# A change to a kernel

A Trainium2 kernel in Tile. Each change is traced through the code before it is run; then its result is given, and at the end why.

## The inputs

The reference program's inputs, by name, type and shape:

~~~text
x: float32 [4, 512, 128]
ctx_1024: float32 [4, 32, 128]
mask_1_bf0: bool [1]
L0_attn_Wq: float32 [128, 1024]
L0_attn_Wk: float32 [128, 1024]
L0_attn_Wv: float32 [128, 1024]
L0_attn_Wg: float32 [128, 1024]
L0_attn_Wa: float32 [128, 16]
L0_attn_ba: float32 [16]
L0_attn_Wo: float32 [1024, 128]
L0_attn_gn_w: float32 [1024]
L0_attn_gn_b: float32 [1024]
L0_xattn_W1: float32 [128, 128]
L0_xattn_b1: float32 [128]
L0_xattn_W2: float32 [128, 128]
L0_xattn_b2: float32 [128]
L0_xattn_W3: float32 [128, 128]
L0_ffn_Wqkv: float32 [6, 128, 3072]
L0_ffn_q_scale: float32 [6, 64]
L0_ffn_k_scale: float32 [6, 64]
L0_ffn_Wo: float32 [6, 1024, 128]
L0_ffn_ln_g: float32 [6, 128]
L0_ffn_ln_b: float32 [6, 128]
L0_ffn_W1: float32 [6, 128, 682]
L0_ffn_b1: float32 [6, 682]
L0_ffn_W2: float32 [6, 341, 128]
L0_ffn_b2: float32 [6, 128]
~~~

## The kernel

This version passes the check below. Parts that the changes do not touch are left out, as marked.

~~~python
from contextlib import ExitStack
from types import SimpleNamespace
import numpy as np
import concourse.bass as bass
import concourse.tile as tile
from concourse import mybir
from concourse.masks import make_identity
F32 = mybir.dt.float32
FR = mybir.dt.float32r
BF = mybir.dt.bfloat16
AF = mybir.ActivationFunctionType
ALU = mybir.AluOpType
AX = mybir.AxisListType
PSUM = bass.MemoryType.PSUM
P = 128
B, S, D = 4, 512, 128
NT = S // P
H, DH = 16, 64
SK = 32
BK = B * SK
DFF = 341
FW = 114
FC = (0, 114, 227)
# ... lines 24 to 27 left out
def tslice(t):
    return slice(t * P, (t + 1) * P)
class Base:
# ... lines 31 to 35 left out
        self.wp = pool("wp", 2)
# ... lines 37 to 48 left out
    def mm(self, name):
        return self.psm.tile([P, 512], F32, tag="mm", name=name)
    def tr(self, name):
        return self.pst.tile([P, 512], F32, tag="tr", name=name)
    def so(self, name):
        return self.pso.tile([P, 512], F32, tag="so", name=name)
    def f(self, name):
        return self.psf.tile([P, 512], F32, tag="f", name=name)
    def split(self, hi, lo, src):
        self.nc.scalar.copy(hi, src)
        self.nc.vector.tensor_tensor(out=lo, in0=src, in1=hi, op=ALU.subtract)
    def mm3(self, out, lhs, rhs, start=True, stop=True):
        nc, (lh, ll), (rh, rl) = self.nc, lhs, rhs
        nc.tensor.matmul(out, lhsT=lh, rhs=rh, start=start, stop=False)
        nc.tensor.matmul(out, lhsT=lh, rhs=rl, start=False, stop=False)
        nc.tensor.matmul(out, lhsT=ll, rhs=rh, start=False, stop=stop)
    def raw(self, name):
        return self.wp.tile([P, 768], F32, tag="raw", name=name)
    def load_split(self, src, shape, tags, name, raw=None, eng=None):
        nc = self.nc
        n = int(np.prod(shape[1:]))
        view = (lambda z: z) if len(shape) == 2 else (lambda z: z.rearrange("p (c m) -> p c m", c=shape[1]))
        hi, lo = (view(self.wp.tile([P, n], FR, tag=t, name=name + s)) for t, s in zip(tags, "hl"))
        raw = view((raw or self.raw)(name + "r")[:, :n])
        nc.sync.dma_start(out=raw, in_=src)
        nc.scalar.copy(hi, raw)
        (eng or nc.gpsimd).tensor_tensor(out=lo, in0=raw, in1=hi, op=ALU.subtract)
        return hi, lo
    def transpose4(self, bank, blocks):
        for t, blk in enumerate(blocks):
            self.nc.tensor.transpose(bank[: blk.shape[1], tslice(t)], blk, self.ident)
# ... lines 80 to 84 left out
    def norm_tok(self, src, name, bank, nt=NT):
        nc = self.nc
        pt = bank(name + "pt")
        self.transpose4(pt, [src[:, tslice(t)] for t in range(nt)])
        st = self.wk.tile([P, NT, 6], F32, tag="lnst", name=name + "st")
# ... lines 90 to 108 left out
    def to_chan(self, tn, name, bank):
        nt = tn.shape[1]
# ... lines 111 to 113 left out
    def store(self, b, tn, t0=0):
# ... lines 115 to 119 left out
class Front:
    def __init__(self, k, stages):
        self.k, self.stages, self.tanh = k, stages, None
# ... lines 123 to 127 left out
        self.W = {}
# ... lines 129 to 135 left out
        ba = ap.tile([P, H], F32, tag="ba", name="ba", bufs=1)
        nc.sync.dma_start(out=ba, in_=a["L0_attn_ba"].unsqueeze(0).broadcast_to([P, H]))
        self.wa, self.ba = wa, ba
        nsel = ap.tile([48, H], F32, tag="nsel", name="nsel", bufs=1)
        nc.sync.dma_start(out=nsel, in_=a["c_nsel"])
        self.nselb = ap.tile([48, H], BF, tag="nselb", name="nselb", bufs=1)
        nc.vector.tensor_copy(self.nselb, nsel)
        self.nselp = ap.tile([48, H, 64], BF, tag="nselp", name="nselp", bufs=1)
        nc.vector.tensor_copy(self.nselp, nsel.unsqueeze(2).to_broadcast([48, H, 64]))
        self.st = {}
        for _ in self.pre(0):
            pass
        for h2 in range(2):
            for n in "qkvg":
                src = a["L0_attn_W" + n][:, h2 * 512 : h2 * 512 + 512]
                if n == "g":
                    tg = (("wo", "wo"), ("w2", "tl"))[h2]
# ... lines 153 to 155 left out
                with k.tc.issue_after(first.ins):
                    self.W[n, h2] = k.load_split(src, [P, 512], tg, f"A{n}{h2}", self.stage, eng)
            if h2 == 0:
                for b in range(1, B):
                    self.load_x(b)
        self.wo = []
        for h2 in range(2):
            src = a["L0_attn_Wo"][h2 * 512 : h2 * 512 + 512].rearrange("(c p) m -> p c m", p=P)
            self.wo.append(k.load_split(src, [P, 4, P], ("w1h", "w1l"), f"Ao{h2}", self.stage))
# ... lines 165 to 168 left out
        nc.vector.tensor_scalar(out=gn, in0=gn, scalar1=0.5, scalar2=None, op0=ALU.mult)
        self.gn = gn
    def stage(self, name):
        return self.ap.tile([P, 512], F32, tag="raw", name=name, bufs=4)
    def load_x(self, b):
# ... lines 174 to 176 left out
        pt = k.tr(f"ptx{b}")
        k.transpose4(pt, [xt[:, t, :] for t in range(NT)])
        return (nc.vector.tensor_copy if b == 0 else nc.scalar.copy)(k.xT[:, b, :], pt)
    def pre(self, b):
        k, nc, ap = self.k, self.k.nc, self.ap
        nb = f"A{b}"
        st = self.st[b] = {}
        xh = k.wk.tile([P, S], FR, tag="yh", name="xh" + nb)
        xl = k.wk.tile([P, S], FR, tag="yl", name="xl" + nb)
        k.split(xh, xl, k.xT[:, b, :])
        st["x"] = (xh, xl)
        pz = k.tr("pz" + nb)[:, 0 : NT * H]
        for t in range(NT):
            nc.tensor.matmul(pz[:, t * H : (t + 1) * H], lhsT=k.xT[:, b, tslice(t)], rhs=self.wa, start=True, stop=True)
        z = ap.tile([P, NT, H], F32, tag="z", name="z" + nb, bufs=2)
        nc.vector.tensor_tensor(
            out=z,
            in0=pz.rearrange("p (t h) -> p t h", t=NT),
            in1=self.ba.unsqueeze(1).to_broadcast([P, NT, H]),
            op=ALU.add,
        )
        e = ap.tile([P, NT, H], F32, tag="e", name="e" + nb, bufs=2)
        nc.scalar.activation(e, z, AF.Abs)
        nc.scalar.activation(e, e, AF.Exp, scale=-1.0)
        nc.scalar.activation(e, e, AF.Ln, bias=1.0)
        sp = ap.tile([P, NT * H], F32, tag="sp", name="sp" + nb, bufs=2)
        nc.vector.scalar_tensor_tensor(
            out=sp.rearrange("p (t h) -> p t h", t=NT), in0=z, scalar=0.0, in1=e, op0=ALU.max, op1=ALU.add
        )
        yield 1
        pc = k.tr("pc" + nb)
        nc.tensor.matmul(pc[:, 0:64], lhsT=self.tri, rhs=sp, start=True, stop=True)
        nc.tensor.matmul(pc[:, 64:128], lhsT=self.ones, rhs=sp, start=True, stop=True)
        c = ap.tile([P, NT, H], F32, tag="c", name="c" + nb, bufs=2)
        nc.vector.tensor_copy(c, pc[:, 0:64].rearrange("p (t h) -> p t h", t=NT))
        negc = ap.tile([P, NT, H], F32, tag="negc", name="negc" + nb, bufs=2)
        nc.vector.tensor_scalar(out=negc, in0=c, scalar1=-1.0, scalar2=None, op0=ALU.mult)
        kd = ap.tile([P, NT, H], F32, tag="kd", name="kd" + nb, bufs=2)
        nc.vector.tensor_tensor(out=kd, in0=c, in1=pc[:, 64:128].rearrange("p (t h) -> p t h", t=NT), op=ALU.subtract)
        nc.scalar.activation(kd, kd, AF.Exp)
        cs = ap.tile([P, NT, 3, H], BF, tag="cs", name="cs" + nb, bufs=2)
        rr = ap.tile([P, NT, H], F32, tag="e", name="rr" + nb, bufs=2)
# ... lines 219 to 223 left out
        yield 1
        pct = k.pst.tile([P, 1024], BF, tag="tr", name="pct" + nb)[0:48, 0:S]
        for t in range(NT):
            nc.tensor.transpose(pct[:, tslice(t)], cs[:, t].rearrange("p s h -> p (s h)"), k.identb)
        cT = ap.tile([48, S], BF, tag="cT", name="cT" + nb, bufs=2)
        nc.vector.tensor_copy(cT, pct)
        st.update(negc=negc, kd=kd, cT=cT)
        yield 1
    def values(self, b, h2):
        k, nc, st = self.k, self.k.nc, self.st[b]
        v = self.ap.tile([P, NT, 512], F32, tag="v", name=f"v{b}{h2}")
        st["v", h2] = v
        xh, xl = st["x"]
        for t in range(NT):
            pv = k.mm(f"pvA{b}{h2}{t}")
            k.mm3(pv, (xh[:, tslice(t)], xl[:, tslice(t)]), self.W["v", h2])
            nc.scalar.copy(v[:, t, :], pv)
            yield 1
    PIECES = 12
    ORDER = (3, 2, 0, -1, 1, 2, 1, 1, -1, 1, 0, -1, 2, 3, 1)
    def pair(self, b, pr):
        k, nc, ap, aq, st = self.k, self.k.nc, self.ap, self.aq, self.st[b]
        h2, p = divmod(pr, 4)
        nm = f"A{b}{pr}"
        cT, negc, kd = st["cT"], st["negc"], st["kd"]
        qk = []
        for n in "qk":
            wh, wl = self.W[n, h2]
            pq = k.mm(f"p{n}j{nm}")
            k.mm3(pq, (wh[:, tslice(p)], wl[:, tslice(p)]), st["x"])
            th = aq.tile([P, S], F32, tag="th", name=f"th{n}{nm}", bufs=3)
            nc.scalar.activation(th, pq, AF.Tanh, scale=0.5)
            q = ap.tile([P, S], F32, tag=n, name=f"{n}{nm}", bufs=3)
            nc.vector.scalar_tensor_tensor(out=q, in0=th, scalar=1.0, in1=pq, op0=ALU.add, op1=ALU.mult)
            qk.append(q)
            yield 1
        q, kk = qk
        pe = k.mm(f"pe{nm}")
        sel = self.nselp[:, 2 * pr : 2 * pr + 2, :].rearrange("k e d -> k (e d)")
        nc.tensor.matmul(pe, lhsT=sel, rhs=cT, start=True, stop=True)
        eb = ap.tile([P, S], F32, tag="eb", name=f"eb{nm}", bufs=3)
        nc.scalar.activation(eb, pe, AF.Exp)
        qd = ap.tile([P, S], F32, tag="qd", name=f"qd{nm}", bufs=3)
        nc.gpsimd.tensor_tensor(out=qd, in0=q, in1=eb, op=ALU.mult)
        dks = []
        for e2 in range(2):
            h = 2 * pr + e2
            pd = k.mm(f"pd{nm}{e2}")
            nc.tensor.matmul(pd, lhsT=self.nselb[:, h : h + 1].to_broadcast([48, P]), rhs=cT, start=True, stop=True)
            dk = ap.tile([P, NT, P], F32, tag="dk", name=f"dk{nm}{e2}", bufs=4)
            for t in range(NT):
                nc.scalar.activation(dk[:, t, :], pd[:, tslice(t)], AF.Relu, bias=negc[:, t, h : h + 1], scale=-1.0)
            nc.scalar.activation(dk, dk, AF.Exp, scale=-1.0)
# ... lines 277 to 285 left out
            dks.append(dk)
            yield 1
        pk = k.tr(f"pk{nm}")
        for t in range(NT - 1):
            nc.tensor.transpose(pk[:, tslice(t)], kk[:, tslice(t)], k.ident)
        kt = ap.tile([P, NT - 1, 2, 64], F32, tag="kt", name=f"kt{nm}")
        nc.vector.tensor_tensor(
            out=kt,
            in0=pk[:, 0 : 3 * P].rearrange("p (t e d) -> p t e d", t=3, e=2),
            in1=kd[:, 0:3, 2 * pr : 2 * pr + 2].unsqueeze(3).to_broadcast([P, 3, 2, 64]),
            op=ALU.mult,
        )
        yield 1
        for e2 in range(2):
            rows = slice(e2 * 64, e2 * 64 + 64)
            ps = k.so(f"ps{nm}{e2}")
            for t in range(NT):
                nc.tensor.matmul(ps[:, tslice(t)], lhsT=kk[rows, tslice(t)], rhs=q[rows, tslice(t)], start=True, stop=True)
            nc.vector.tensor_tensor(out=dks[e2], in0=ps.rearrange("p (t i) -> p t i", t=NT), in1=dks[e2], op=ALU.mult)
            yield 1
        self.ensure("v", b, h2)
        v = st["v", h2]
        pu = k.tr(f"pu{nm}")
# ... lines 309 to 319 left out
        for t in range(1, NT - 1):
            nc.vector.scalar_tensor_tensor(
# ... lines 322 to 325 left out
                op0=ALU.mult,
                op1=ALU.add,
            )
        yield 1
        po = k.so(f"poA{nm}")
        for t in range(NT):
            for e2 in range(2):
                rows = slice(e2 * 64, e2 * 64 + 64)
                nc.tensor.matmul(
                    po[rows, tslice(t)],
# ... lines 336 to 340 left out
                if t > 0:
                    nc.tensor.matmul(po[rows, tslice(t)], lhsT=s[rows, t - 1, :], rhs=qd[rows, tslice(t)], start=False, stop=True)
        s6 = aq.tile([P, 6], F32, tag="s6", name=f"s6{nm}")
        nc.vector.bn_stats(out=s6, in_=po)
        gs = aq.tile([P, 8], F32, tag="gs", name="gs" + nm, bufs=3)
        mean, var, mh, u, sc, nb = (gs[:, j : j + 1] for j in range(6))
        nc.vector.bn_aggr(out=gs[:, 0:2], in_=s6)
        o = aq.tile([P, S], F32, tag="oS", name=f"oS{nm}", bufs=4)
        nc.scalar.copy(o, po)
        yield 1
        pg = k.tr("pgn" + nm)
# ... lines 352 to 354 left out
        nc.vector.scalar_tensor_tensor(out=u, in0=u, scalar=u, in1=var, op0=ALU.mult, op1=ALU.add)
        wh, wl = self.W["g", h2]
        pq = k.mm(f"pg{nm}")
        k.mm3(pq, (wh[:, tslice(p)], wl[:, tslice(p)]), st["x"])
        th = aq.tile([P, S], F32, tag="th", name=f"thg{nm}", bufs=3)
        self.tanh = nc.scalar.activation(th, pq, AF.Tanh, scale=0.5)
        yield 1
        pg2 = k.tr("pgn2" + nm)
        nc.tensor.matmul(pg2[:, 0:1], lhsT=self.blk, rhs=u, start=True, stop=True)
        nc.vector.tensor_scalar(out=sc, in0=pg2[:, 0:1], scalar1=16.0 * EPS, scalar2=None, op0=ALU.add)
        k.rsqrt(sc, sc)
        nc.vector.tensor_tensor(out=sc, in0=sc, in1=self.gn[:, 0, pr : pr + 1], op=ALU.mult)
        nc.vector.scalar_tensor_tensor(
            out=nb, in0=mh, scalar=sc, in1=self.gn[:, 1, pr : pr + 1], op0=ALU.mult, op1=ALU.subtract
        )
        nc.vector.tensor_scalar(out=o, in0=o, scalar1=sc, scalar2=nb, op0=ALU.mult, op1=ALU.subtract)
        nc.vector.scalar_tensor_tensor(out=o, in0=th, scalar=1.0, in1=o, op0=ALU.add, op1=ALU.mult)
        oh = aq.tile([P, S], FR, tag="oh", name=f"oh{nm}")
        ol = aq.tile([P, S], FR, tag="ol", name=f"ol{nm}")
        nc.scalar.copy(oh, o)
        nc.gpsimd.tensor_tensor(out=ol, in0=o, in1=oh, op=ALU.subtract)
        yield 1
        if pr == 0:
            st["acc"] = k.f(f"acc{b}")
        wh, wl = (w[:, p, :] for w in self.wo[h2])
        k.mm3(st["acc"], (wh, wl), (oh, ol), start=(pr == 0), stop=(pr == 7))
        yield 1
    def finish(self, b):
        k, nc = self.k, self.k.nc
        z = self.aq.tile([P, S], F32, tag="zz", name=f"zA{b}", bufs=1)
        nc.vector.tensor_tensor(out=z, in0=k.xT[:, b, :], in1=self.st[b]["acc"], op=ALU.add)
        yield 1
        tn = k.norm_tok(z, f"A{b}n", k.tr)
        yield 1
        nc.scalar.copy(k.xT[:, b, :], k.to_chan(tn, f"A{b}n", k.tr))
        yield 1
    def ensure(self, *key):
        for j, (kk, gen) in enumerate(self.aux):
            if kk == key:
                for _ in gen:
                    pass
                del self.aux[j]
                return
    def run_a(self, hook):
        units = [(b, pr) for b in range(B) for pr in range(8)]
        self.aux = aux = []
        order = self.ORDER
        live, cnt = [], []
        for i in range(len(units) + max(order)):
            if i == 0:
                for _ in self.values(0, 0):
                    pass
            if i == 1 and "B" in self.stages:
                aux.append((("B",), self.setup_b()))
            for o in order:
                if o < 0:
                    if aux and next(aux[0][1], None) is None:
                        aux.pop(0)
                    continue
                if not 0 <= i - o < len(units):
                    continue
                b, pr = units[i - o]
                if i - o == len(live):
                    if pr == 0:
                        self.ensure("pre", b)
                    live.append(self.pair(b, pr))
                    cnt.append(0)
                next(live[i - o])
                cnt[i - o] += 1
                if cnt[i - o] == 2:
                    if pr == 2:
                        aux.insert(0, (("v", b, 1), self.values(b, 1)))
                    if pr == 6 and b + 1 < B:
                        aux.insert(0, (("v", b + 1, 0), self.values(b + 1, 0)))
                    if pr == 4 and b + 1 < B:
                        aux.insert(0, (("pre", b + 1), self.pre(b + 1)))
                    if b == B - 1 and pr % 4 == 3:
                        hook(pr // 4)
                if cnt[i - o] == self.PIECES and pr == 7:
                    aux.append((("n", b), self.finish(b)))
                    if "B" in self.stages:
                        aux.append((("x", b), self.cross(b)))
        return [g for _, g in aux]
    def setup_b(self):
        k, nc, ap, a = self.k, self.k.nc, self.aq, self.k.a
        raw = k.raw("braw")[:, :512].rearrange("p (c m) -> p c m", c=4)
        nc.sync.dma_start(out=raw[:, 0, :], in_=a["ctx_1024"].rearrange("b k d -> (b k) d"))
        for j in range(3):
            nc.sync.dma_start(out=raw[:, 1 + j, :], in_=a[f"L0_xattn_W{j + 1}"])
        bb = ap.tile([P, 2], F32, tag="bbb", name="bbb", bufs=1)
        for j in range(2):
            nc.sync.dma_start(out=bb[:, j : j + 1], in_=a[f"L0_xattn_b{j + 1}"].unsqueeze(1))
        one = ap.tile([1, P], F32, tag="bone", name="bone", bufs=1)
        nc.gpsimd.memset(one, 1.0)
        pt = k.tr("Bpt")
        k.transpose4(pt, [raw[:, j, :] for j in (0, 2, 3)])
        yield 1
        T = ap.tile([P, 3, P], F32, tag="bT", name="bT", bufs=1)
        nc.scalar.copy(T, pt[:, 0 : 3 * P].rearrange("p (c n) -> p c n", c=3))
        ctxT, W2T, W3T = (T[:, j, :] for j in range(3))
        pk = k.tr("Bpk")
        nc.tensor.matmul(pk[:, 0:BK], lhsT=W2T, rhs=ctxT, start=True, stop=True)
        kT = ap.tile([P, BK], F32, tag="bkT", name="bkT", bufs=1)
        nc.vector.tensor_scalar(out=kT, in0=pk[:, 0:BK], scalar1=bb[:, 1:2], scalar2=None, op0=ALU.add)
        yield 1
        pm = k.tr("Bpm")
        nc.tensor.matmul(pm[:, 0:BK], lhsT=raw[:, 1, :], rhs=kT, start=True, stop=True)
        nc.tensor.matmul(pm[0:1, P : P + BK], lhsT=bb[:, 0:1], rhs=kT, start=True, stop=True)
        M = ap.tile([P, BK], F32, tag="bM", name="bM", bufs=1)
        nc.vector.tensor_copy(M, pm[:, 0:BK])
        br = ap.tile([1, BK], F32, tag="bbr", name="bbr", bufs=1)
        nc.vector.tensor_copy(br, pm[0:1, P : P + BK])
        yield 1
        pw = k.tr("Bpw")
        cw = ap.tile([SK, B, P], F32, tag="bcw", name="bcw", bufs=1)
        for b in range(B):
            nc.tensor.matmul(pw[0:SK, tslice(b)], lhsT=ctxT[:, b * SK : (b + 1) * SK], rhs=W3T, start=True, stop=True)
        nc.vector.tensor_copy(cw, pw[0:SK, 0 : B * P].rearrange("p (b n) -> p b n", b=B))
        self.bw = (M, br, cw, one)
        yield 1
    def cross(self, b):
        k, nc, ap = self.k, self.k.nc, self.aq
        M, br, cw, one = self.bw
        nm = f"B{b}"
        keys = slice(b * SK, (b + 1) * SK)
        pq = k.tr("pq" + nm)[:, 0 : NT * SK].rearrange("p (t k) -> p t k", t=NT)
        for t in range(NT):
            nc.tensor.matmul(pq[:, t, :], lhsT=k.xT[:, b, tslice(t)], rhs=M[:, keys], start=True, stop=False)
            nc.tensor.matmul(pq[:, t, :], lhsT=one, rhs=br[:, keys], start=False, stop=True)
        mx = ap.tile([P, NT], F32, tag="bmx", name="mx" + nm, bufs=2)
        nc.vector.tensor_reduce(out=mx, in_=pq, op=ALU.max, axis=AX.X)
        e = ap.tile([P, NT, SK], F32, tag="be", name="e" + nm, bufs=2)
        nc.vector.tensor_tensor(out=e, in0=pq, in1=mx.unsqueeze(2).to_broadcast([P, NT, SK]), op=ALU.subtract)
        nc.scalar.activation(e, e, AF.Exp, scale=1.0 / 32.0)
        su = ap.tile([P, NT], F32, tag="bsu", name="su" + nm, bufs=2)
        nc.vector.tensor_reduce(out=su, in_=e, op=ALU.add, axis=AX.X)
        nc.vector.reciprocal(su, su)
        nc.vector.tensor_tensor(out=e, in0=e, in1=su.unsqueeze(2).to_broadcast([P, NT, SK]), op=ALU.mult)
        yield 1
        pp = k.tr("pp" + nm)
        k.transpose4(pp, [e[:, t, :] for t in range(NT)])
        pT = ap.tile([P, S], F32, tag="zz", name="pT" + nm, bufs=1)[:SK]
        nc.scalar.copy(pT, pp[0:SK, :])
        yield 1
        py = k.mm("py" + nm)
        nc.tensor.matmul(py, lhsT=cw[:, b, :], rhs=pT, start=True, stop=True)
        z = ap.tile([P, S], F32, tag="zz", name="z" + nm, bufs=1)
        nc.vector.tensor_tensor(out=z, in0=k.xT[:, b, :], in1=py, op=ALU.add)
        yield 1
        tn = k.norm_tok(z, nm, k.tr)
        yield 1
        nc.scalar.copy(k.xT[:, b, :], k.to_chan(tn, nm, k.tr))
        yield 1
    def run(self, hook):
        if "A" in self.stages:
            return self.run_a(hook)
        hook(0)
        hook(1)
# ... lines 513 to 527 stand in the diff
        nc, a = k.nc, k.a
        self.X = ck.tile([P, B, S + 1], F32, tag="X", name="X", bufs=1)
        nc.gpsimd.memset(self.X[64:P, :, 0:1], 0.0)
        msk = k.raw("msk")[:, :128].rearrange("p (c m) -> p c m", c=2)
        nc.sync.dma_start(out=msk, in_=a["c_mask"])
# ... lines 533 to 543 stand in the diff
            with k.tc.issue_after(tanh.ins), k.tc.high_priority():
                nc.scalar.preload_act_table_set(LN_EXP)
    def put_x(self, b):
        nc, X, xT = self.k.nc, self.X, self.k.xT
        nc.vector.tensor_copy(X[0:64, b, 0:S], xT[0:64, b, :])
        nc.vector.tensor_copy(X[64:P, b, 1 : S + 1], xT[64:P, b, :])
# ... lines 550 to 564 stand in the diff
        for j, nm in ((0, "L0_ffn_q_scale"), (2, "L0_ffn_k_scale")):
            src = a[nm][l : l + 1, :]
            nc.sync.dma_start(out=sc[:, j, :], in_=src.broadcast_to([P, DH]))
            nc.sync.dma_start(out=sc[:, j + 1, 0:hf], in_=src[:, hf:DH].broadcast_to([P, hf]))
            nc.sync.dma_start(out=sc[:, j + 1, hf:DH], in_=src[:, 0:hf].broadcast_to([P, hf]))
        tl = self.wp.tile([P, 4, NT, DH], F32, tag="tl", name=f"tl{l}", bufs=2)
        for j in range(2):
            raw = self.k.raw(f"tb{l}{j}")[:, :512].rearrange("p (c t d) -> p c t d", c=2, t=NT)
            nc.sync.dma_start(out=raw, in_=a["c_tabs"][:, 2 * j : 2 * j + 2])
            for c in range(2):
                jj = 2 * j + c
                nc.gpsimd.tensor_tensor(
                    out=tl[:, jj], in0=raw[:, c], in1=sc[:, jj : jj + 1, :].to_broadcast([P, NT, DH]), op=ALU.mult
                )
        W["tl"] = tl
    def load_ffn(self, W, l):
        k, nc, a, wp = self.k, self.k.nc, self.k.a, self.wp
        bi = wp.tile([P, 9], F32, tag="bi", name=f"bi{l}", bufs=2)
        b1 = a["L0_ffn_b1"][l]
        cols = [g * DFF + c for g in range(2) for c in FC]
        for j, n0 in enumerate(cols):
            nc.sync.dma_start(out=bi[:FW, j : j + 1], in_=b1[n0 : n0 + FW].unsqueeze(1))
        for j, nm in ((6, "L0_ffn_b2"), (7, "L0_ffn_ln_g"), (8, "L0_ffn_ln_b")):
            nc.sync.dma_start(out=bi[:, j : j + 1], in_=a[nm][l].unsqueeze(1))
        n = 2 * DFF
        hi = wp.tile([P, n], FR, tag="w1h", name=f"w1h{l}", bufs=2)
        lo = wp.tile([P, n], FR, tag="w1l", name=f"w1l{l}", bufs=2)
        raw = k.raw(f"w1r{l}")[:, :n]
        nc.sync.dma_start(out=raw, in_=a["L0_ffn_W1"][l])
        pb = k.f(f"pb{l}")
        for j, n0 in enumerate(cols):
            nc.tensor.matmul(pb[:FW, j : j + 1], lhsT=raw[:, n0 : n0 + FW], rhs=bi[:, 8:9], start=True, stop=True)
        nc.vector.tensor_tensor(out=bi[:FW, 0:6], in0=bi[:FW, 0:6], in1=pb[:FW, 0:6], op=ALU.add)
        nc.scalar.mul(hi, raw, bi[:, 7:8])
        nc.vector.scalar_tensor_tensor(out=lo, in0=raw, scalar=bi[:, 7:8], in1=hi, op0=ALU.mult, op1=ALU.subtract)
        w2 = a["L0_ffn_W2"][l]
        w2t = wp.tile([P, 3, P], F32, tag="w2", name=f"w2{l}", bufs=2)[:FW]
        nc.sync.dma_start(out=w2t[:, 0:2], in_=w2[0 : 2 * FW].rearrange("(c p) m -> p c m", p=FW))
        nc.gpsimd.memset(w2t[0:1, 2], 0.0)
        nc.sync.dma_start(out=w2t[1:FW, 2], in_=w2[2 * FW : DFF])
        W.update(bi=bi, w1=(hi, lo), w2=w2t)
    def prep(self, l, b):
        k = self.k
        yh = k.wk.tile([P, S], FR, tag="yh", name=f"yh{l}{b}")
        yl = k.wk.tile([P, S], FR, tag="yl", name=f"yl{l}{b}")
        k.split(yh, yl, self.X[:, b, 0:S])
        return {"y": (yh, yl)}
    def unit(self, i, l, b, h2, t, W, bst):
        k, nc, ck = self.k, self.k.nc, self.ck
# ... lines 614 to 620 stand in the diff
        y = tuple(z[:, ts] for z in bst["y"])
        tl = W["tl"]
        n2 = ck.tile([P, 2, 8], F32, tag="n2", name=f"n2{nm}", bufs=3)
        rot = []
        for j, n in enumerate("qk"):
            ps = k.mm(f"p{n}{nm}")
            k.mm3(ps, y, W[n, h2])
            sq = ck.tile([P, 512], F32, tag="sq", name=f"sq{n}{nm}")
            nc.scalar.activation(sq, ps, AF.Square)
            psv = ps.rearrange("p (h d) -> p h d", d=DH)
            t1 = ck.tile([P, 8, DH], F32, tag="t1", name=f"t1{n}{nm}", bufs=6)
            nc.vector.tensor_tensor(
                out=t1, in0=psv, in1=tl[:, 2 * j, t : t + 1, :].to_broadcast([P, 8, DH]), op=ALU.mult
            )
            t2 = ck.tile([P, 8, DH], F32, tag="t2", name=f"t2{n}{nm}")
            tab = tl[:, 2 * j + 1, t : t + 1, :].rearrange("p o (z d) -> p o z d", z=2)
            nc.vector.tensor_tensor(
                out=t2.rearrange("p h (z d) -> p h z d", z=2),
                in0=psv.rearrange("p h (z d) -> p h z d", z=2)[:, :, ::-1, :],
                in1=tab.to_broadcast([P, 8, 2, 32]),
                op=ALU.mult,
            )
            nc.vector.tensor_reduce(out=n2[:, j], in_=sq.rearrange("p (h d) -> p h d", d=DH), op=ALU.add, axis=AX.X)
# ... lines 644 to 655 stand in the diff
        nc.scalar.activation(r, r, AF.Exp, scale=-0.5)
        u = ck.tile([P, 2, 8], F32, tag="u", name=f"u{nm}", bufs=3)
        nc.vector.scalar_tensor_tensor(out=u, in0=n2, scalar=-0.5, in1=r, op0=ALU.mult, op1=ALU.mult)
        nc.vector.tensor_tensor(out=u, in0=u, in1=r, op=ALU.mult)
        nc.vector.scalar_tensor_tensor(out=r, in0=u, scalar=1.5, in1=r, op0=ALU.add, op1=ALU.mult)
        for j in range(2):
            nc.gpsimd.tensor_tensor(
                out=rot[j], in0=rot[j], in1=r[:, j].unsqueeze(2).to_broadcast([P, 8, DH]), op=ALU.mult
            )
        yield 1
# ... lines 666 to 679 stand in the diff
            k.transpose4(pt, [rot[j][:, 2 * p : 2 * p + 2, :].rearrange("p h d -> p (h d)") for p in range(4)])
            ptv = pt.rearrange("p (a n) -> p a n", a=4)
            if n == "q":
                nc.scalar.copy(qT, ptv)
            else:
                for hp in range(2):
                    rows = slice(hp * 64, hp * 64 + 64)
                    nc.scalar.copy(kb[rows, :, hp, :], ptv[rows])
            yield 1
        sb = k.so(f"s{nm}")
        sv = sb.rearrange("p (a e k) -> p a e k", a=4, e=2)
        s8 = sb.rearrange("p (a k) -> p a k", a=8)
        m = min(t, 1)
        nc.tensor.matmul(
            s8,
            lhsT=k.identb,
            rhs=self.mskb[:, m : m + 1, :].to_broadcast([P, 8, 64]),
            start=True,
            stop=False,
            skip_group_check=True,
        )
        for p in range(4):
            for w in range(4):
                rows = slice(32 * w, 32 * w + 32)
                if w > 0:
                    parts = [(sv[rows, p, :, :], kb[:, p, :, 32 * w - 32 : 32 * w + 32])]
                else:
                    parts = [(sv[rows, p, :, 32:64], kb[:, p, :, 0:32])]
                    if t > 0:
                        parts.append((sv[rows, p, :, 0:32], st["kprev"][:, p, :, 96:128]))
                for o, rh in parts:
                    nc.tensor.matmul(o, lhsT=qT[:, p, rows], rhs=rh, start=False, stop=True, skip_group_check=True)
        st["kprev"] = kb
        yield 1
# ... lines 714 to 766 stand in the diff
        bi = W["bi"]
        n = nt * P
        cols = slice(t0 * P, t0 * P + n)
        last = l == self.depth - 1
        bank = k.mm if last and b == B - 1 else k.f
        tn = k.norm_tok(self.X[:, b, cols], n0, bank, nt)
        yield 1
        pc = k.to_chan(tn, n0, bank)
        xh = k.wk.tile([P, S], FR, tag="yh", name="xh" + n0)[:, :n]
        xl = k.wk.tile([P, S], FR, tag="yl", name="xl" + n0)[:, :n]
        k.split(xh, xl, pc)
        wh, wl = W["w1"]
        yield 1
# ... lines 780 to 793 stand in the diff
            nc.scalar.preload_act_table_set(LN_EXP)
        if last:
# ... lines 796 to 804 stand in the diff
            yield 1
            k.store(b, k.norm_tok(z, "z" + n0, bank, nt), t0)
            yield 1
            return
        for rows, x in self.x_parts(b):
            nc.vector.scalar_tensor_tensor(
                out=x[:, cols], in0=py[rows], scalar=bi[rows, 6:7], in1=x[:, cols], op0=ALU.add, op1=ALU.add
            )
        yield 1
    def run(self, aux, late):
        depth = self.depth
        units = [(l, b, h2, t) for l in range(depth) for b in range(B) for h2 in range(2) for t in range(NT)]
        n = len(units)
        Ws, bsts, live, stage, ffns = self.Ws, {}, [], [], []
        for b in range(B - 1):
            self.put_x(b)
        if not aux:
            self.put_x(B - 1)
            self.cl = late()
        bsts[0, 0] = self.prep(0, 0)
        self.load_ffn(Ws[0], 0)
        for i in range(n + max(self.ORDER)):
            for o in self.ORDER:
                if o < 0:
                    if aux:
                        drive(aux)
                        drive(aux)
                        if not aux:
                            self.put_x(B - 1)
                            self.cl = late()
                    else:
                        for _ in range(1 if i < n - 4 else 2):
                            drive(ffns)
                    continue
                if not 0 <= i - o < n:
                    continue
                l, b, h2, t = units[i - o]
                if i - o == len(live):
                    live.append(self.unit(i, l, b, h2, t, Ws[l], bsts[l, b]))
# ... lines 844 to 850 stand in the diff
                            self.load_tables(Ws[l + 1], l + 1)
                            self.load_ffn(Ws[l + 1], l + 1)
                        self.load_half(Ws[l + 1], l + 1, h2)
# ... lines 854 to 867 stand in the diff
                    ffns.remove(g)
def kernel_body(tc, a, stages="ABC"):
    with ExitStack() as stack:
        k = Base(tc, stack, a)
        nc = k.nc
        front = Front(k, stages)
        layers = Layers(k, a["L0_ffn_Wqkv"].shape[0])
        aux = front.run(layers.early if "C" in stages else lambda h2: None)
        front.ap_cm.__exit__(None, None, None)
        if "C" in stages:
            ck = stack.enter_context(tc.tile_pool(name="ck", bufs=2))
            vd = stack.enter_context(tc.tile_pool(name="vd", bufs=2, space=bass.MemoryType.DRAM))
            layers.setup(ck, vd, front.tanh)
            def late():
                front.aq_cm.__exit__(None, None, None)
                return stack.enter_context(tc.tile_pool(name="cl", bufs=2, side="right"))
            layers.run(aux, late)
        while aux:
            drive(aux)
        if "C" not in stages:
            for b in range(B):
                k.store(b, k.norm_tok(k.xT[:, b, :], f"z{b}", k.tr))
            front.aq_cm.__exit__(None, None, None)
def constants():
    f = np.float32
    half = np.arange(0, DH, 2, dtype=f)
    inv_freq = (f(1.0) / np.power(f(10000.0), half / f(DH), dtype=f)).astype(f)
    t = np.arange(S, dtype=f)
    fr = (t[:, None] * inv_freq[None, :]).astype(f)
    base = ((half + f(0.4 * DH)) / f(1.4 * DH)).astype(f)
    power = ((t - f(S // 2)) / f(16)).astype(f)
    sc = np.power(base[None, :], power[:, None], dtype=f)
    inv = (f(1.0) / sc).astype(f)
    cos, sin = np.cos(fr), np.sin(fr)
    cat = lambda u, v: np.concatenate([u, v], -1)
    tabs = np.stack(
        [
            cat(cos * sc, cos * sc) * f(8.0),
            cat(-sin * sc, sin * sc) * f(8.0),
            cat(cos * inv, cos * inv),
            cat(-sin * inv, sin * inv),
        ]
    ).astype(f)
    tabs = np.ascontiguousarray(tabs.reshape(4, NT, P, DH).transpose(2, 0, 1, 3))
# ... lines 912 to 918 left out
    att = np.stack(
# ... lines 920 to 924 left out
        axis=1,
# ... lines 926 to 928 left out
_INS = [
# ... lines 930 to 945 left out
    "L0_ffn_Wqkv",
    "L0_ffn_q_scale",
    "L0_ffn_k_scale",
    "L0_ffn_Wo",
# ... lines 950 to 971 left out
~~~

## The check

Each version is built for the chip and then run in the instruction-level simulator with its race detector on. The run must end, and the outputs must be finite and agree with the reference within bounds. A version can fail by a data race, a semaphore race, a deadlock, NaN or inf, wrong values, a read of memory that it has not written, or a refusal by the build. The simulator fills memory that was never written with NaN and refuses most reads of bytes that still belong to an earlier tile. Tile gives a tile its slot at its first write; tiles of one tag take their slots in the order in which the code first writes them, while other ready work may be reordered; a deadlock over slots is found when the kernel is built.

## Change 1, to the kernel above

~~~diff
--- before.py
+++ after.py
@@ -513,15 +513,15 @@
         return ([self.setup_b()] if "B" in self.stages else []) + [self.cross(b) for b in range(B) if "B" in self.stages]
 class Layers:
     NKB, NVB = 3, 3
-    ORDER = (0, 3, -1, 2, 2, 3, 0, 3, 0, 0, 1, 1)
+    ORDER = (0, 3, -1, 2, 2, 3, 0, 0, 0, 0, 1, 1)
+    PIECES = 11
+    NBIAS = 3
     def __init__(self, k, depth):
         self.k, self.wp, self.depth = k, k.wp, depth
         self.Ws = {0: {}}
     def early(self, h2):
         self.load_half(self.Ws[0], 0, h2)
         if h2 == 1:
-            for j in range(2):
-                self.load_wo(self.Ws[0], 0, j)
             self.load_tables(self.Ws[0], 0)
     def setup(self, ck, vd, tanh):
         k, self.ck, self.vd = self.k, ck, vd
@@ -533,11 +533,12 @@
         self.mskb = ck.tile([P, 2, 64], BF, tag="mskb", name="mskb", bufs=1)
         nc.vector.tensor_copy(self.mskb, msk)
         self.kb = [ck.tile([P, 4, 2, P], F32, tag=f"kb{i}", name=f"kb{i}", bufs=1) for i in range(self.NKB)]
-        self.vb = [ck.tile([P, 4, 2, 256], F32, tag=f"vb{i}", name=f"vb{i}", bufs=1) for i in range(self.NVB)]
+        self.vb = [ck.tile([P, 4, 512], F32, tag=f"vb{i}", name=f"vb{i}", bufs=1) for i in range(self.NVB)]
         for z in self.kb:
             nc.vector.memset(z, 0.0)
         for z in self.vb:
-            nc.gpsimd.memset(z, 0.0)
+            for r0 in (0, 64):
+                nc.gpsimd.memset(z[r0 : r0 + 32, 0, :], 0.0)
         if tanh is None:
             nc.scalar.preload_act_table_set(LN_EXP)
         else:
@@ -550,15 +551,29 @@
     def x_parts(self, b):
         return ((slice(0, 64), self.X[0:64, b, 0:S]), (slice(64, P), self.X[64:P, b, 1 : S + 1]))
     def load_half(self, W, l, h2):
-        wqkv = self.k.a["L0_ffn_Wqkv"][l]
-        for j, n in enumerate("qkv"):
-            c0 = j * H * DH + h2 * 512
-            W[n, h2] = self.k.load_split(wqkv[:, c0 : c0 + 512], [P, 512], (f"w{n}h", f"w{n}l"), f"w{n}{l}{h2}")
-    def load_wo(self, W, l, h2):
-        wo = self.wp.tile([P, 4, P], F32, tag="wo", name=f"wo{l}{h2}", bufs=2)
-        src = self.k.a["L0_ffn_Wo"][l, h2 * 512 : h2 * 512 + 512]
-        self.k.nc.sync.dma_start(out=wo, in_=src.rearrange("(c p) m -> p c m", p=P))
-        W["o", h2] = wo
+        k, nc, a = self.k, self.k.nc, self.k.a
+        wqkv = a["L0_ffn_Wqkv"][l]
+        nm = f"{l}{h2}"
+        cols = lambda j: slice(j * H * DH + h2 * 512, j * H * DH + h2 * 512 + 512)
+        for j, n in enumerate("qk"):
+            W[n, h2] = k.load_split(wqkv[:, cols(j)], [P, 512], (f"w{n}h", f"w{n}l"), f"w{n}{nm}")
+        wo = self.wp.tile([P, 4, P], F32, tag="wo", name=f"wo{nm}", bufs=2)
+        src = a["L0_ffn_Wo"][l, h2 * 512 : h2 * 512 + 512]
+        nc.sync.dma_start(out=wo, in_=src.rearrange("(c p) m -> p c m", p=P))
+        raw = k.raw(f"wv{nm}r")[:, :512]
+        nc.sync.dma_start(out=raw, in_=wqkv[:, cols(2)])
+        pt = k.tr(f"wvt{nm}")
+        k.transpose4(pt, [raw[:, tslice(p)] for p in range(4)])
+        wt = k.raw(f"wt{nm}")[:, :512]
+        nc.scalar.copy(wt, pt)
+        hi, lo = (self.wp.tile([P, 2, 512], FR, tag=f"wv{z}", name=f"wv{nm}{z}") for z in "hl")
+        for e in range(2):
+            rows = slice(e * 64, e * 64 + 64)
+            ps = k.mm(f"wvo{nm}{e}")
+            for p in range(4):
+                nc.tensor.matmul(ps[:, tslice(p)], lhsT=wt[rows, tslice(p)], rhs=wo[rows, p, :], start=True, stop=True)
+            k.split(hi[:, e], lo[:, e], ps)
+        W["v", h2] = (hi, lo)
     def load_tables(self, W, l):
         nc, a, hf = self.k.nc, self.k.a, DH // 2
         sc = self.wp.tile([P, 4, DH], F32, tag="sc", name=f"sc{l}", bufs=1)
@@ -614,7 +629,9 @@
         nm = f"{l}{b}{h2}{t}"
         ts = tslice(t)
         if t == 0:
-            bst[h2] = {"vd": self.vd.tile([S, 2, 256], F32, tag="vd", name=f"vd{nm}")}
+            bst[h2] = {"vd": self.vd.tile([S, 2, 512], F32, tag="vd", name=f"vd{nm}")}
+            if h2 == 0:
+                bst["O"] = k.so(f"O{nm}").rearrange("p (t c) -> p t c", t=NT)
         st = bst[h2]
         vd = st["vd"]
         kb, vb = self.kb[i % self.NKB], self.vb[i % self.NVB]
@@ -644,12 +661,14 @@
             nc.gpsimd.tensor_tensor(out=t1, in0=t1, in1=t2, op=ALU.add)
             rot.append(t1)
             yield 1
-        pv = k.mm(f"pv{nm}")
-        k.mm3(pv, y, W["v", h2])
-        v = ck.tile([P, 2, 256], F32, tag="v", name=f"v{nm}")
-        nc.scalar.copy(v.rearrange("p e (a d) -> p e a d", a=4), pv.rearrange("p (a e d) -> p e a d", a=4, e=2))
-        nc.sync.dma_start(out=vd[ts], in_=v)
-        yield 1
+        v = ck.tile([P, 2, 512], F32, tag="v", name=f"v{nm}")
+        for e in range(2):
+            pv = k.mm(f"pv{nm}{e}")
+            k.mm3(pv, y, tuple(z[:, e] for z in W["v", h2]))
+            nc.scalar.copy(v[:, e], pv)
+            if e == 1:
+                nc.sync.dma_start(out=vd[ts], in_=v)
+            yield 1
         nc.vector.tensor_scalar(out=n2, in0=n2, scalar1=1e-24, scalar2=None, op0=ALU.max)
         r = ck.tile([P, 2, 8], F32, tag="r", name=f"r{nm}", bufs=3)
         nc.scalar.activation(r, n2, AF.Ln)
@@ -666,14 +685,13 @@
         for hp in range(2):
             r0 = hp * 64
             own = vd[ts, hp, :].rearrange("(w r) c -> r w c", r=32)
-            nc.sync.dma_start(out=vb[r0 + 32 : r0 + 64, :, hp, :], in_=own)
+            nc.sync.dma_start(out=vb[r0 + 32 : r0 + 64, :, :], in_=own)
             if t == 0:
-                nc.gpsimd.memset(vb[r0 : r0 + 32, 0, hp, :], 0.0)
                 prev = vd[0:96, hp, :].rearrange("(w r) c -> r w c", r=32)
-                nc.sync.dma_start(out=vb[r0 : r0 + 32, 1:4, hp, :], in_=prev)
+                nc.sync.dma_start(out=vb[r0 : r0 + 32, 1:4, :], in_=prev)
             else:
                 prev = vd[t * P - 32 : t * P + 96, hp, :].rearrange("(w r) c -> r w c", r=32)
-                nc.sync.dma_start(out=vb[r0 : r0 + 32, :, hp, :], in_=prev)
+                nc.sync.dma_start(out=vb[r0 : r0 + 32, :, :], in_=prev)
         qT = ck.tile([P, 4, P], F32, tag="qT", name=f"qT{nm}")
         for j, n in enumerate("qk"):
             pt = k.tr(f"pt{n}{nm}")
@@ -714,53 +732,50 @@
         mx = ck.tile([P, 8], F32, tag="mx", name=f"mx{nm}")
         nc.vector.tensor_reduce(out=mx, in_=s8, op=ALU.max, axis=AX.X, negate=True)
         pr = ck.tile([P, 8, 64], F32, tag="pr", name=f"pr{nm}", bufs=3)
-        for h in range(6):
+        na = self.NBIAS
+        for h in range(na):
             nc.scalar.activation(pr[:, h, :], s8[:, h, :], AF.Exp, bias=mx[:, h : h + 1])
         nc.vector.tensor_tensor(
-            out=pr[:, 6:8, :], in0=s8[:, 6:8, :], in1=mx[:, 6:8].unsqueeze(2).to_broadcast([P, 2, 64]), op=ALU.add
+            out=pr[:, na:8, :],
+            in0=s8[:, na:8, :],
+            in1=mx[:, na:8].unsqueeze(2).to_broadcast([P, 8 - na, 64]),
+            op=ALU.add,
         )
-        nc.scalar.activation(pr[:, 6:8, :], pr[:, 6:8, :], AF.Exp)
-        hs = ck.tile([P, 8, 32], F32, tag="hs", name=f"hs{nm}")
-        nc.gpsimd.tensor_tensor(out=hs, in0=pr[:, :, 0:32], in1=pr[:, :, 32:64], op=ALU.add)
+        nc.scalar.activation(pr[:, na:8, :], pr[:, na:8, :], AF.Exp)
         su = ck.tile([P, 8], F32, tag="su", name=f"su{nm}", bufs=3)
-        nc.vector.tensor_reduce(out=su, in_=hs, op=ALU.add, axis=AX.X)
+        nc.vector.tensor_reduce(out=su, in_=pr, op=ALU.add, axis=AX.X)
         nc.vector.reciprocal(su, su)
+        nc.gpsimd.tensor_tensor(out=pr, in0=pr, in1=su.unsqueeze(2).to_broadcast([P, 8, 64]), op=ALU.mult)
         yield 1
         pp = k.tr(f"pp{nm}")
         k.transpose4(pp, [pr[:, 2 * p : 2 * p + 2, :].rearrange("p e k -> p (e k)") for p in range(4)])
         pT = ck.tile([P, 4, P], F32, tag="pT", name=f"pT{nm}")
         nc.scalar.copy(pT, pp.rearrange("p (a n) -> p a n", a=4))
         yield 1
-        ob = k.so(f"o{nm}")
-        ov = ob.rearrange("p (a e d) -> p a e d", a=4, e=2)
+        O = bst["O"]
         for p in range(4):
             for w in range(4):
                 rows = slice(32 * w, 32 * w + 32)
                 nc.tensor.matmul(
-                    ov[rows, p], lhsT=pT[:, p, rows], rhs=vb[:, w, :, p * 64 : p * 64 + 64], start=True, stop=True
+                    O[rows, t],
+                    lhsT=pT[:, p, rows],
+                    rhs=vb[:, w, tslice(p)],
+                    start=(h2 == t == p == 0),
+                    stop=(h2 == 1 and p == 3),
+                    skip_group_check=True,
                 )
-        on = ck.tile([P, 8, DH], F32, tag="on", name=f"on{nm}")
-        nc.vector.tensor_tensor(
-            out=on,
-            in0=ob.rearrange("p (h d) -> p h d", h=8),
-            in1=su.unsqueeze(2).to_broadcast([P, 8, DH]),
-            op=ALU.mult,
-        )
-        yield 1
-        po = k.tr(f"po{nm}")
-        k.transpose4(po, [on[:, 2 * p : 2 * p + 2, :].rearrange("p h d -> p (h d)") for p in range(4)])
-        if t % 2 == 0:
-            st["oT"] = ck.tile([P, 4, 2 * P], F32, tag="oT", name=f"oT{nm}")
-        oT = st["oT"]
-        nc.scalar.copy(oT[:, :, tslice(t % 2)], po.rearrange("p (c k) -> p c k", c=4))
-        if t % 2 == 1:
-            pw = k.f(f"pw{nm}")[:, : 2 * P]
-            for c in range(4):
-                nc.tensor.matmul(pw, lhsT=W["o", h2][:, c, :], rhs=oT[:, c, :], start=(c == 0), stop=(c == 3))
-            for rows, x in self.x_parts(b):
-                x = x[:, (t - 1) * P : (t + 1) * P]
-                nc.vector.tensor_tensor(out=x, in0=x, in1=pw[rows], op=ALU.add)
-        yield 1
+        yield 1
+    def add_attention(self, l, b, O, t0=0, nt=NT):
+        k, nc = self.k, self.k.nc
+        nm = f"a{l}{b}{t0}"
+        on = self.ck.tile([P, NT, P], F32, tag="on", name=f"on{nm}", bufs=1)
+        nc.scalar.copy(on[:, :nt], O[:, t0 : t0 + nt])
+        pt = k.tr(f"po{nm}")
+        k.transpose4(pt, [on[:, t] for t in range(nt)])
+        n = nt * P
+        for rows, x in self.x_parts(b):
+            x = x[:, t0 * P : t0 * P + n]
+            nc.vector.tensor_tensor(out=x, in0=x, in1=pt[rows, :n], op=ALU.add)
     def ffn(self, l, b, W, t0=0, nt=NT):
         k, nc, ck = self.k, self.k.nc, self.cl
         n0 = f"f{l}{b}{t0}"
@@ -780,14 +795,14 @@
         sfx = "0" if nt < NT and t0 == 0 else ""
         gt = ck.tile([FW, 3, n], F32, tag="gt" + sfx, name="gt" + n0, bufs=1)
         hid = []
+        def half(c, g):
+            ps = bank(f"ph{n0}{c}{g}")[:FW, :n]
+            o = g * DFF + FC[c]
+            k.mm3(ps, (wh[:, o : o + FW], wl[:, o : o + FW]), (xh, xl))
+            return ps, bi[:FW, 3 * g + c : 3 * g + c + 1]
         for c in range(3):
-            h = ck.tile([FW, n], F32, tag="hid" + sfx, name=f"hid{n0}{c}", bufs=3)
-            hid.append(h)
-            for g, dst in ((1, gt[:, c, :]), (0, h)):
-                ps = bank(f"ph{n0}{c}{g}")[:FW, :n]
-                o = g * DFF + FC[c]
-                k.mm3(ps, (wh[:, o : o + FW], wl[:, o : o + FW]), (xh, xl))
-                nc.scalar.activation(dst, ps, AF.Identity, bias=bi[:FW, 3 * g + c : 3 * g + c + 1])
+            ps, bias = half(c, 1)
+            nc.scalar.activation(gt[:, c, :], ps, AF.Identity, bias=bias)
             yield 1
         ge = nc.scalar.activation(gt, gt, AF.Gelu)
         with k.tc.issue_after(ge.ins), k.tc.high_priority():
@@ -796,9 +811,14 @@
             z = k.xT[:, b, cols]
             for rows, x in self.x_parts(b):
                 nc.vector.tensor_tensor(out=z[rows], in0=z[rows], in1=x[:, cols], op=ALU.add)
+        for c in range(3):
+            ps, bias = half(c, 0)
+            h = ck.tile([FW, n], F32, tag="hid" + sfx, name=f"hid{n0}{c}", bufs=3)
+            nc.vector.scalar_tensor_tensor(out=h, in0=ps, scalar=bias, in1=gt[:, c, :], op0=ALU.add, op1=ALU.mult)
+            hid.append(h)
+            yield 1
         py = k.f(f"py{n0}")[:, :n]
         for c in range(3):
-            nc.gpsimd.tensor_tensor(out=hid[c], in0=hid[c], in1=gt[:, c, :], op=ALU.mult)
             nc.tensor.matmul(py, lhsT=W["w2"][:, c, :], rhs=hid[c], start=(c == 0), stop=(c == 2))
         if last:
             nc.vector.scalar_tensor_tensor(out=z, in0=py, scalar=bi[:, 6:7], in1=z, op0=ALU.add, op1=ALU.add)
@@ -844,7 +864,7 @@
                     stage.append(0)
                 next(live[i - o])
                 stage[i - o] += 1
-                if stage[i - o] == 4:
+                if stage[i - o] == 5:
                     if t == NT - 1 and b == B - 1 and l + 1 < depth:
                         if h2 == 0:
                             Ws[l + 1] = {}
@@ -854,14 +874,11 @@
                     j = i - o + 1
                     if j < n and units[j][2:] == (0, 0):
                         bsts[units[j][:2]] = self.prep(*units[j][:2])
-                if stage[i - o] == 11 and t % 2 == 1:
-                    if t == NT - 1 and b == B - 1 and l + 1 < depth:
-                        self.load_wo(Ws[l + 1], l + 1, h2)
-                    if h2 == 1:
-                        if l == depth - 1 and b == B - 1:
-                            ffns.append(self.ffn(l, b, Ws[l], t - 1, 2))
-                        elif t == NT - 1:
-                            ffns.append(self.ffn(l, b, Ws[l]))
+                if stage[i - o] == self.PIECES and t % 2 == 1 and h2 == 1:
+                    nt = 2 if l == depth - 1 and b == B - 1 else NT
+                    if (t + 1) % nt == 0:
+                        self.add_attention(l, b, bsts[l, b]["O"], t + 1 - nt, nt)
+                        ffns.append(self.ffn(l, b, Ws[l], t + 1 - nt, nt))
         while ffns:
             for g in ffns[::-1]:
                 if next(g, None) is None:
~~~

### Trace

**Step 1. Hunks.**
- `ORDER`: second-to-last 3 becomes 0; `PIECES = 11`, `NBIAS = 3`; `load_wo` leaves `early`.
- `setup`: `vb` becomes [P,4,512]; the memset covers only rows 0:32 and 64:96 of window 0.
- `load_half`: loads `wo`, transposes Wv (tags "raw", "tr"), forms Wv·Wo per head ("mm"), splits into "wvh"/"wvl" [P,2,512].
- `unit`: `vd` [S,2,512]; `bst["O"]` on tag "so"; v in two pieces; `vb` DMAs lose the `hp` axis; the t==0 memset is removed.
- Softmax: normalised in `pr` on GpSimd; the output accumulates into `O`; new `add_attention` ("on", "tr").
- `ffn`: gate half first, value half fused on VectorE.
- `run`: triggers at stages 5 and `PIECES`.

**Step 2. Do yields match `ORDER`?** The tuple has five 0s, two 1s, two 2s, two 3s: 11 calls. Yields: q, k (2), v (2), rotation (1), transposes (2), scores (1), softmax (1), pT (1), O (1) = 11. Stage 0 is pieces 1-5, stage 1 pieces 6-7, stage 2 pieces 8-9, stage 3 pieces 10-11. The order within a trip i is 0,3,-1,2,2,3,0,0,0,0,1,1. So piece 11 of unit i-3 precedes pieces 2-5 of unit i, and the `vb` DMAs (piece 6) of unit i-1 come last. The count agrees with `PIECES`.

**Step 3. `vb` ring, three slots.** Unit u fills its slot in trip u+1 and reads it in trip u+3 (piece 11). If the index `i` is the unit's first trip u, unit u+3 fills the same slot in trip u+4, after that read. No early overwrite. Coverage at t==0: rows 32:64 and 96:128 get windows 0-3 from `own`; rows 0:32 and 64:96 get windows 1:4 from `prev`; window 0 of those rows comes from the setup memset. Unit 0 (slot 0) therefore reads only written bytes. Unit 4 (t=0, slot 1) finds unit 1's values there, finite but not zero. They are multiplied by `pT` rows for keys 0:32 of window 0. With `m = min(t, 1)` = 0 those scores hold only the `mskb` value, since `if t > 0` skips the `kprev` part. The mask values are in lines left out. The previous-window columns must already have been masked, because otherwise exp(0) terms would have entered `su`. A near-zero weight times a finite value contributes nothing measurable.

**Step 4. Layout of the fused weight.** `raw[:, tslice(p)]` is [D, 2 heads × 64]; transposed, `wt[rows e, tslice(p)]` is [d, D] for head 2p+e. `wo[rows e, p, :]` is Wo row p·128+e·64+d, the same head. The product `ps[:, tslice(p)]` is [D, 128]. lhsT and rhs start on the same partition (0 or 64). e=0 and e=1 are different row tiles and each has its own `k.mm` tile, so they do not share a bank. Each matmul is a single start/stop group. `v[:, e, p·128:]` lands in `vb` rows e·64 onward; `pT[:, p]` has partitions (e, key). The contraction sums both heads' projected outputs, and p and h2 accumulate to 16 heads. The mathematics matches the old path.

**Step 5. Written-bits of `O`.** `start=(h2 == t == p == 0)` fires four times, w=0..3, once per quadrant. The Trainium skill, "PSUM — Partial Sum Buffer", states that such a matmul clears the bits of the whole bank on the quadrants it writes. Columns of t=1,2,3 then have clear bits: p=0 overwrites, p=1..3 add. At h2=1 all bits are set and everything adds. For the last batch of the last layer, `add_attention(…, 0, 2)` reads t=0,1 after unit (1,1), while t=2,3 continue; bank-level ordering between ScalarE and TensorE is Tile's. The accumulation is right in program order.

**Step 6. Slots of tag "so".** `O` is first written at piece 11 of unit 8k (trip 8k+3) and last read in `add_attention` after unit 8k+7 (trip 8k+10). The next `O` is first written in trip 8k+11, after that read. `sb` of unit u is written at piece 8 and read last at piece 9, both in trip u+2. At most `O` plus one `sb` are live. The `bufs` of `pso` is left out. In `pair`, `po` is written at piece 8 and fully read inside that piece, so two slots are not proven by the printed lines; four PSUM pools share eight banks. With two slots nothing cycles.

**Step 7. Weight tags across layers.** `W["v", h2]` is read at pieces 3-4. `load_half(l+1, h2)` runs at stage 5 of unit (l, B-1, h2, 3), after the last read of the tile it replaces. With `wp` at two buffers it takes that slot. The shift from 4 to 5 follows the extra piece. The new `wo` is read only inside `load_half`. Tag "raw": q, k, `raw`, `wt` in turn; `raw` is released by the transposes. Closed.

**Step 8. `early` during the front phase.** `wo` is now loaded at `hook(0)` (pair 27, piece 2) and `hook(1)` (pair 31, piece 2). Front keeps `W["g", 0]` in tags `("wo", "wo")`, both slots. Its last read is in pair 27 at piece 10. Front `ORDER` gives two pieces in stage 0, five in stage 1, three in stage 2, so piece 10 is issued two trips after `hook(0)`. The DMA into `wo` needs a slot freed by a later-written matmul. Slots are given at first write and ready work may be reordered, so the DMA can be deferred. Is there a cycle? The `wvo` matmuls first-write "mm" tiles, written in code before `pg{nm}` of pair 27, which is `k.mm(f"pg{nm}")`. Tiles of one tag are first written in code order. So `pg` of pair 27 waits on the first write of `wvo000`. That write reads `wo`. The `wo` DMA needs a "wo" slot, and both are held by `hi`, `lo` of `W["g", 0]`. Those are released only after `k.mm3(pq, (wh[:, tslice(p)], …` of pair 27, the write of `pg`. The cycle is closed: pg → wvo → wo → release of Wg → pg.

**Step 9. Does anything break the cycle?** Both tiles carry tag "wo" per `tg = (("wo", "wo"), ("w2", "tl"))[h2]`, and `wp = pool("wp", 2)` with `bufs=2` on `wo` gives two slots. Lines 153-155, which set `tg` for other names, are left out; for "g" it is printed. `load_split` allocates from `self.wp`, the pool `Layers` uses. Pair 27 is b=3, pr=3, h2=0, and `hook(pr // 4)` fires at `cnt == 2`. The removed `load_wo` fed no "mm" tile in the front phase, so its waiting blocked no pair.

**Step 10. Remaining places.** `ffn`: `scalar_tensor_tensor` has one PSUM tensor input, legal; `gt` is written before its read. Space per partition: "wvh"/"wvl" +8 KiB, `v` +4 KiB, `vb` unchanged at 8 KiB; "hs", "oT" and one "on" buffer go. The total cannot be formed.

**Step 11. Weighing.** The slot cycle of step 8 holds on every schedule and would be found at build, before any simulation. A space refusal is possible but unshown and ranks below it. The forecast is a deadlock over the "wo" and "mm" slots at `hook(0)`.

Verdict before the run: it deadlocks (chance of passing: 10 in 100).

### Result

The version deadlocked.

~~~text
DeadlockException: Deadlock detected!
Tile wo00_3811 (needed by I-3812, InstDMACopy from kernel.py::562) is waiting for a slot of tag 'wo' of pool 'wp' (bufs=2); all of that tag's slots are held by Ag0h_173, Ag0l_174.
Tile w21_8247 (needed by I-8249, InstMemset from kernel.py::618) is waiting for a slot of tag 'w2' of pool 'wp' (bufs=2); all of that tag's slots are held by Ag1h_221, w20_4707.
Tile sc1_8207 (needed by I-8208, InstDMACopy from kernel.py::582) is waiting for a slot of tag 'sc' of pool 'wp' (bufs=1); all of that tag's slots are held by sc0_4436.
Tile bi2_12515 (needed by I-12516, InstDMACopy from kernel.py::601) is waiting for a slot of tag 'bi' of pool 'wp' (bufs=2); all of that tag's slots are held by bi0_4683, bi1_8223.
Tile wk01r_4405 (needed by I-4406, InstDMACopy from kernel.py::73) is waiting for a slot of tag 'raw' of pool 'wp' (bufs=2); all of that tag's slots are held by wq01r_4399, wt00_3820.
Tile wq01h_4397 (needed by I-4401, InstTensorCopy from kernel.py::74) is waiting for a slot of tag 'wqh' of pool 'wp' (bufs=2); all of that tag's slots are held by Aq1h_203, wq00h_3799.
If the tiles on a line above must be live at the same time, raise bufs= for their tag or give some of them another tag.
  line 985, in kernel: with tile.TileContext(nc) as tc:
~~~

## Why change 1 failed

Another version passed the same check. Against the failing version (the hunks that bear on the fault; 7 others are left out):

~~~diff
--- before.py
+++ after.py
@@ -429,7 +429,9 @@
                     if pr == 4 and b + 1 < B:
                         aux.insert(0, (("pre", b + 1), self.pre(b + 1)))
                     if b == B - 1 and pr % 4 == 3:
-                        hook(pr // 4)
+                        hook(pr // 4, False)
+                if cnt[i - o] == 10 and b == B - 1 and pr % 4 == 3:
+                    hook(pr // 4, True)
                 if cnt[i - o] == self.PIECES and pr == 7:
                     aux.append((("n", b), self.finish(b)))
                     if "B" in self.stages:
@@ -519,7 +521,10 @@
     def __init__(self, k, depth):
         self.k, self.wp, self.depth = k, k.wp, depth
         self.Ws = {0: {}}
-    def early(self, h2):
+    def early(self, h2, values):
+        if values:
+            self.load_values(self.Ws[0], 0, h2)
+            return
         self.load_half(self.Ws[0], 0, h2)
         if h2 == 1:
             self.load_tables(self.Ws[0], 0)
@@ -551,17 +556,17 @@
     def x_parts(self, b):
         return ((slice(0, 64), self.X[0:64, b, 0:S]), (slice(64, P), self.X[64:P, b, 1 : S + 1]))
     def load_half(self, W, l, h2):
+        for j, n in enumerate("qk"):
+            src = self.k.a["L0_ffn_Wqkv"][l][:, j * H * DH + h2 * 512 : j * H * DH + h2 * 512 + 512]
+            W[n, h2] = self.k.load_split(src, [P, 512], (f"w{n}h", f"w{n}l"), f"w{n}{l}{h2}")
+    def load_values(self, W, l, h2):
         k, nc, a = self.k, self.k.nc, self.k.a
-        wqkv = a["L0_ffn_Wqkv"][l]
         nm = f"{l}{h2}"
-        cols = lambda j: slice(j * H * DH + h2 * 512, j * H * DH + h2 * 512 + 512)
-        for j, n in enumerate("qk"):
-            W[n, h2] = k.load_split(wqkv[:, cols(j)], [P, 512], (f"w{n}h", f"w{n}l"), f"w{n}{nm}")
         wo = self.wp.tile([P, 4, P], F32, tag="wo", name=f"wo{nm}", bufs=2)
         src = a["L0_ffn_Wo"][l, h2 * 512 : h2 * 512 + 512]
         nc.sync.dma_start(out=wo, in_=src.rearrange("(c p) m -> p c m", p=P))
         raw = k.raw(f"wv{nm}r")[:, :512]
-        nc.sync.dma_start(out=raw, in_=wqkv[:, cols(2)])
+        nc.sync.dma_start(out=raw, in_=a["L0_ffn_Wqkv"][l][:, 2 * H * DH + h2 * 512 : 2 * H * DH + h2 * 512 + 512])
         pt = k.tr(f"wvt{nm}")
         k.transpose4(pt, [raw[:, tslice(p)] for p in range(4)])
         wt = k.raw(f"wt{nm}")[:, :512]
~~~

The front phase keeps `W["g", 0]` in both slots of tag "wo": `tg = (("wo", "wo"), ("w2", "tl"))[h2]` with two buffers. The message names the holders `Ag0h_173`, `Ag0l_174` and the waiter `wo00_3811`. `hook(pr // 4)` fires at piece 2 of pair 27 (b=3, pr=3), and `load_half` now both loads `wo` and feeds it to matmuls that first-write the "mm" tiles `wvo`. The last read of `W["g", 0]` is the `k.mm3` into `k.mm(f"pg{nm}")`, in piece 10 of that pair. The deciding rule is the checker's: tiles of one tag are first written in code order. So `pg` waits for `wvo`, `wvo` for the `wo` DMA, and the DMA for the release that follows `pg`. The message prints only slot waits; the "mm" link comes from the code, and the other lines are likely stalls behind it.

In the original kernel `load_wo` ran at `h2 == 1`, written after that read, and fed no front-phase matmul.

The repair moves the work into `load_values`, called by `hook(pr // 4, True)` at `cnt[i - o] == 10`, after `pg` is written in code. The order is reversed, a true cure.

On a chip. The build stops while the instructions are being ordered, so no program exists and nothing reaches a chip.

The trace in hindsight. The forecast was right. Step 8 decided it: `wo` waits for slots held by `W["g", 0]`, whose last reader follows the `wvo` matmuls in tag "mm" order; the message names those holders. Step 1 is false in "second-to-last 3": the last of the three 3s in `ORDER` becomes 0. Step 6 is false in "written at piece 8": `po` is written and fully read in piece 9, after yields for q, k, two `dk`, `kt`, two scores and the state update. Steps 3, 6 and 10 rested on left-out lines (mask values, `bufs` of `pso`, space total). The message reports no space refusal and no wait on "so". The printed hunks of the passing version do not touch the `vb` memset of step 3 or the `start=(h2 == t == p == 0)` of step 5; the hunks left out are not known.

To carry over. When a weight load that borrows a tag still held by an earlier phase gains consumers, or moves earlier, check whether those consumers first-write tiles of a tag that the holder's last reader also writes later in code order.
